# A change to a kernel

A Trainium2 kernel in raw Bass. Each change is traced through the code before it is run; then its result is given, and at the end why.

## The inputs

The reference program's inputs, by name, type and shape:

~~~text
x: float32 [4, 128, 512]
ctx_1024: float32 [4, 2048, 512]
_lenS2: int32 [4]
L0_xattn_Wq: float32 [512, 1024]
L0_xattn_Wk: float32 [512, 1024]
L0_xattn_Wv: float32 [512, 1024]
L0_xattn_Wo: float32 [1024, 512]
L0_xattn_q_norm_w: float32 [64]
L0_xattn_k_norm_w: float32 [64]
L0_attn_w_qkv: float32 [512, 3, 16, 64]
L0_attn_b_qkv: float32 [3, 16, 64]
L0_attn_w_out: float32 [16, 64, 512]
L0_attn_b_out: float32 [512]
L0_ffn_w_gate: float32 [1536, 512]
L0_ffn_w_up: float32 [1536, 512]
L0_ffn_w_down: float32 [512, 1536]
~~~

## The kernel

This version passes the check below. Parts that the changes do not touch are left out, as marked.

~~~python
from contextlib import ExitStack
import concourse.bass as bass
from concourse import mybir
F32 = mybir.dt.float32
F32R = mybir.dt.float32r
F16 = mybir.dt.float16
BF16 = mybir.dt.bfloat16
I32 = mybir.dt.int32
ALU = mybir.AluOpType
ACT = mybir.ActivationFunctionType
AX_X = mybir.AxisListType.X
ABSMAX = bass.bass_isa.ReduceOp.absmax
P = 128
B = 4
D = 512
KD = D // P
S = 2048
HEADS, HD = 16, 64
E = HEADS * HD
HH = 8
HALVES = HEADS // HH
CHUNK = 512
TILES = CHUNK // P
CHUNKS = S // CHUNK
UNITS = HALVES * B
GROUPS = HEADS // 2
PROJS = B * GROUPS * CHUNKS
PARTS = 2 * PROJS
SCORE_LAG, EXP_LAG, PV_LAG = 7, 15, 18
CTX_RAWS, KTS, VS, PROBS, PTS, QS = 4, 3, 11, 10, 3, 3
PIECES = 3 * 12
WGROUP = 4
W_FIRST, W_EVERY, W_BATCH = 2, 3, PIECES // B
SIDE_COLS = (0, 2, 1, 3, 4, 5)
DRAINED = 8 + 4 * len(SIDE_COLS)
SIDES = DRAINED + 8
S_FIRST, S_EVERY, S_BATCH = 5, 4, 14
X_AT = (-1, 11, 15, 19)
Q_LOAD = 5
BQK_AT = 52
X0_AT = (2, 4, 5)
Q_AT = {2: (0, 0), 18: (1, 0), 22: (2, 0), 26: (3, 0), 31: (0, 1), 35: (1, 1), 39: (2, 1), 43: (3, 1)}
Q_UNITS = list(Q_AT.values())
OUT_FIRST, NORM_AT, WO_FIRST = (258, 262, 266), (262, 266), 249
MIN_SCALE = 1e-12
ROUND = 1.5 * 2.0 ** 23
VW = HD + 1
FF = 1536
KF = FF // P
BLOCK = 32
LN_EPS = 1e-5
RMS_EPS = 1e-5
C_UP, W_UP = 256.0, 8192.0
CW = 1.0 / (C_UP * W_UP)
Q_UP, K_UP, V_UP, P_UP = 32.0, 1024.0, 16.0, 4096.0
W2_UP = 16.0
PE_TURNS = PARTS - 16
WARM_DRAIN, WARM_DOWN = 2, 44
LN_P_UP = 8.317766166719343
S_SCALE = 1.0 / (Q_UP * K_UP * 8.0)
NEG = -1e30
LOWEST = -3e38
def wait(eng, semaphore, value):
    if not isinstance(value, int) or value > 0:
        eng.wait_ge(semaphore, value)
def program(nc, x, ctx_t, lens, wq, wk, wv, wo, q_norm, k_norm, w_qkv, b_qkv, w_out, b_out,
            w_gate, w_up, w_down, out):
    with ExitStack() as whole:
        of_stage = [None, []]
        def sb(name, shape, dt, ctx=whole):
            return ctx.enter_context(nc.sbuf_tensor(name, shape, dt))
        def sems(ctx, names):
            handles = [nc.alloc_semaphore(n) for n in names.split()]
            if ctx is not of_stage[0]:
                of_stage[:] = [ctx, []]
                def give_back(held=of_stage[1]):
                    nc.clear_and_free_semaphores(held)
                    nc.all_engine_barrier()
                ctx.callback(give_back)
            of_stage[1].extend(handles)
            return handles
        pair = [whole.enter_context(nc.psum_tensor(f"pair{i}", [P, 4, 256], F32)) for i in range(2)]
        bank = [pair[i // 2][:, 2 * (i % 2):2 * (i % 2) + 2, :].rearrange("p a n -> p (a n)") for i in range(4)]
        bank += [whole.enter_context(nc.psum_tensor(f"bank{i}", [P, 512], F32)) for i in range(4, 8)]
        resid = sb("resid", [P, B, D], F32)
        q_kept = nc.dram_tensor("q_kept", [B, HALVES, P, 2, HH // 2, P], F16, kind="Internal").ap()
        w_kept = nc.dram_tensor("w_kept", [PIECES, P, 2 * D], F16, kind="Internal").ap()
# ... lines 88 to 90 left out
        side_kept = nc.dram_tensor("side_kept", [SIDES, P, 2 * D], F16, kind="Internal").ap()
# ... lines 92 to 119 left out
def project(nc, to, x_hi, x_lo, w_hi, w_lo, between=None):
    n = len(x_hi)
    for k in range(n):
        if between:
            between(k)
        nc.tensor.matmul(to, x_hi[k], w_hi[k], start=(k == 0), stop=False)
        nc.tensor.matmul(to, x_hi[k], w_lo[k], start=False, stop=False)
        mm = nc.tensor.matmul(to, x_lo[k], w_hi[k], start=False, stop=(k == n - 1))
    return mm
def cross_attention(nc, sems, sb, bank, g):
    with ExitStack() as c:
        half_neg, wkv_hi, wkv_lo, ctx_raw, ctx_hi, ctx_lo = (
            g[n] for n in ("half_neg", "wkv_hi", "wkv_lo", "ctx_raw", "ctx_hi", "ctx_lo"))
        resid, ot, xt, wo_at, w_qkv_at, side_kept, side_in, ot_in, xt_in, o_parts, bqk = (
            g[n] for n in ("resid", "ot", "xt", "wo_at", "w_qkv_at", "side_kept", "side_in", "ot_in", "xt_in", "o_parts", "bqk"))
        o_rec, o_n = g["o_rec"], g["o_n"]
        side_raw = [sb(f"side_raw{i}", [P, D], F32, c) for i in range(2)]
        side_parts = [sb(f"side_parts{i}", [P, 2, D], F16, c) for i in range(2)]
        ident, ident16 = g["ident"], g["ident16"]
        q_stack = sb("q_stack", [P, 2, HH, HD], F16, c)
        q_turned = ot[:, 1, 0, :, :].rearrange("p (a h) q -> p a h q", a=2)
        xt0 = [ot[:, 2 + i, :, :, :].rearrange("p a h q -> p (a h q)").rearrange("p (k s) -> p k s", k=KD) for i in range(2)]
        x_rows, x_parts = side_raw[0], side_parts[0]
        q_sq = side_raw[1][:, :].rearrange("p (h e) -> p h e", h=HH)
        q_raw = side_parts[1][:, :, :].rearrange("p a n -> p (a n)").bitcast(F32).rearrange("p (h e) -> p h e", h=HH)
        wq_at = [t[:, :, 6:8, :].rearrange("p k g n -> p k (g n)") for t in (wkv_hi, wkv_lo)]
        qk_norm = sb("qk_norm", [P, 2, HD], F32, c)
# ... lines 147 to 175 left out
        NB = D // BLOCK
        q_st = [sb(f"q_now{i}", [P, 2, P], F16, c) for i in range(QS)]
        w_raw = [sb(f"ffn_raw{i}", [P, NB, BLOCK], F32, c) for i in range(2)]
        w_parts = g["row_parts"]
        w_turned = [sb(f"ffn_turned{i}", [P, 2 * KD, P], F16, c) for i in range(2)]
        w_top, w_sc, w_inv = (sb(n, [P, NB], F32, c) for n in ("w_top", "w_sc", "w_inv"))
        w_up = [sb(f"w_up{i}", [P, NB], F32, c) for i in range(2)]
        xn = [w_raw[i][:, :, :].rearrange("p a i -> p (a i)") for i in range(2)]
        xn_parts = w_parts
        x_in = sems(c, " ".join(f"x_in{i}" for i in range(B)))
        xt0_in = sems(c, " ".join(f"xt0_in{i}" for i in range(B)))
        consts, norm_in, norm_done, stat0, agg0, v_eps0, rs0, x0_done, xh0_done, xl0_done = sems(
            c, "consts norm_in norm_done ln0_stat ln0_agg ln0_v_eps ln0_rs x0_done xh0_done xl0_done")
        qp_done, q_sq_done, q_ss_done, q_ms_done, q_rinv_done, q_rw_done, q_w_done, q_hi_done, q_lo_done = sems(
            c, "qp_done q_sq_done q_ss_done q_ms_done q_rinv_done q_rw_done q_w_done q_hi_done q_lo_done")
        q_turned_in = sems(c, "q_turned_in")[0]
        q_out = sems(c, "q_out0")[0]
# ... lines 193 to 195 left out
        bqk_in = sems(c, "bqk_in bqk_done")
        side_raw_in = sems(c, "side_raw_in0 side_raw_in1")
        side_kept_done = sems(c, "side_kept0 side_kept1")
        side_hi_done, side_lo_done = sems(c, "side_hi_done side_lo_done")
        q_in = sems(c, " ".join(f"q_in{i}" for i in range(QS)))
        w_in = sems(c, "ffn_in0 ffn_in1")
        w_kept_done = sems(c, "w_kept0 w_kept1")
        w_turned_in = sems(c, "w_turned0 w_turned1")
        w_top_done, w_sc_done, w_inv_done, w_up_done, w_div_done, w_int_done, w_deq_done, w_hi_done, w_lo_done = sems(
            c, "w_top_done w_sc_done w_inv_done w_up_done w_div_done w_int_done w_deq_done w_hi_done w_lo_done")
        zero_done = sems(c, "zero_done")[0]
        ctx_in = sems(c, " ".join(f"ctx_in{i}" for i in range(CTX_RAWS)))
# ... lines 208 to 216 left out
        p_done, p_hi_done, p_lo_done, pv_done, o_done = sems(c, "p_done p_hi_done p_lo_done pv_done o_done")
# ... lines 218 to 221 left out
        def k_of(d):
            return pair[d % 2][:, :, 0:2 * HD].rearrange("p t (h e) -> p t h e", h=2)
        def v_of(d):
            return pair[d % 2][:, :, 2 * HD:4 * HD].rearrange("p t (h e) -> p t h e", h=2)
        def part(lag, slot):
            n = slot - lag
            return n if 0 <= n < PARTS else None
        ITEMS = {-1: [("w", 0, 0), ("w", 1, 0)] + [("c", 0, t) for t in range(4)]}
# ... lines 230 to 244 left out
        def raw_of(j):
            return probs[j][:, :].rearrange("p (k s) -> p k s", k=KD) if j < PROBS else ctx_raw[(j - PROBS) % CTX_RAWS]
        def raw_in(j):
            n, i = divmod(j - PROBS, CTX_RAWS)
            return (first_in[j], 16) if j < PROBS else (ctx_in[i], 16 * (n + 1))
        def split(slot):
            return ITEMS.get(slot, [])
        def item_rows(item):
            kind, i, j = item
            if kind == "c":
                return g["ctx_t"][i * CHUNKS + j // TILES, j % TILES]
            if kind == "w":
                return g[("wk", "wv")[i]].rearrange("(k p) n -> p k n", p=P)[:, :, 2 * HD * j:2 * HD * (j + 1)]
            return g["wq"].rearrange("(k p) n -> p k n", p=P)[:, :, D * i + P * j:D * i + P * (j + 1)]
        def item_at(part, item):
            kind, i, j = item
            if kind == "c":
                return (ctx_hi, ctx_lo)[part][:, j, :, :]
            if kind == "w":
                return (wkv_hi, wkv_lo)[part][:, :, j, 2 * HD * i:2 * HD * (i + 1)]
            return wq_at[part][:, :, P * j:P * (j + 1)]
        def q_unit(lag, slot):
            return Q_UNITS.index(Q_AT[slot - lag]) if slot - lag in Q_AT else None
        def x_batch(lag, slot):
            return X_AT.index(slot - lag) if slot - lag in X_AT else None
        def pair_of_scores(slot):
            if slot == SCORE_LAG + 1:
                return 0
            d, odd = divmod(slot - SCORE_LAG, 2)
            return d if 0 < d < PROJS and not odd else None
        def scores_read(slot):
            if slot == SCORE_LAG + 2:
                return [0, 1]
            n = slot - SCORE_LAG - 1
            return [n] if 2 <= n < PARTS else []
        def head_of(n):
            return 2 * (n // 8) + n % 2
        LAST = PARTS + PV_LAG
        def whole_unit(lag, slot):
            n = part(PV_LAG + lag, slot)
            return n // 8 if n is not None and n % 8 == 7 and n < PARTS - 1 else None
        def batch_at(lag, slot):
            return NORM_AT.index(slot - lag) if slot - lag in NORM_AT else None
        def side(lag, slot):
            b, at = divmod(slot - lag, 2 * CHUNKS * GROUPS)
            j, at = divmod(at - S_FIRST, S_EVERY)
            return S_BATCH * (b - 1) + j if at == 0 and 0 <= j < S_BATCH and 1 <= b < B and S_BATCH * (b - 1) + j < SIDES else None
        def side_rows(j):
            if j < GROUPS:
                return g["wo"][j * P:(j + 1) * P, :]
            if j >= DRAINED:
                return g["w_out"][(j - DRAINED) * P:(j - DRAINED + 1) * P, :]
            n, k = SIDE_COLS[(j - GROUPS) // KD], (j - GROUPS) % KD
            return g["w_qkv"][k * P:(k + 1) * P, n * D:(n + 1) * D]
        def side_home(j):
            if j < GROUPS:
                return wo_at[:, :, j, :]
            n, k = SIDE_COLS[(j - GROUPS) // KD], (j - GROUPS) % KD
            return w_qkv_at[:, :, k, n * D:(n + 1) * D]
        def weight(lag, slot):
            b, at = divmod(slot - lag, 2 * CHUNKS * GROUPS)
            j, at = divmod(at - 2 * W_FIRST - (6 if b == 0 else 0), 2 * W_EVERY)
            return W_BATCH * b + j if at == 0 and 0 <= j < W_BATCH and 0 <= b < B else None
        def weight_rows(j):
            i, k = divmod(j, KF)
            if i < 2:
                return (g["w_gate"], g["w_up"])[i][k * P:(k + 1) * P, :]
            return g["w_down"][k // (KF // KD) * P:(k // (KF // KD) + 1) * P, k % (KF // KD) * D:(k % (KF // KD) + 1) * D]
        @block.sync
        def _(sp):
            def load(j):
                if j >= PROBS + CTX_RAWS:
                    sp.wait_ge(item_lo_done, j - CTX_RAWS + 1)
                sp.dma_start(raw_of(j), item_rows(item_list[j])).then_inc(raw_in(j)[0], 16)
# ... lines 319 to 325 left out
            for slot in range(-1, LAST):
# ... lines 327 to 334 left out
                    sp.wait_ge(p_lo_done, n + 1)
                    wait(sp, pv_done, n - PTS + 1)
                    sp.dma_start_transpose(pt[n % PTS][:, :, :],
                                           p_parts[n % PTS][:, :, :].rearrange("p a k -> p (a k)")).then_inc(pt_in[n % PTS], 16)
                d = slot // 2 - 2
                if slot % 2 == 0 and 0 <= d < PROJS:
                    sp.wait_ge(k_lo_done, d + 1)
                    if d >= KTS:
                        sp.wait_ge(s_done, d - KTS + 1)
                    sp.dma_start_transpose(kt[d % KTS][:, :, :],
                                           k_lh[d % 2][:, :, :].rearrange("p a n -> p (a n)")).then_inc(kt_in[d % 2], 16)
                for item in split(slot):
                    if PROBS + CTX_RAWS <= no[item] + CTX_RAWS < len(item_list):
                        load(no[item] + CTX_RAWS)
                if (b := x_batch(5 if slot > 5 else 0, slot)) is not None:
                    sp.wait_ge(xl0_done, b + 1)
                    for i in range(2):
                        sp.dma_start_transpose(xt0[i][:, :, b * P:(b + 1) * P], x_parts[:, i, :]).then_inc(xt0_in[b], 16)
                if (m := q_unit(5, slot)) is not None:
                    if m == 1:
                        sp.wait_ge(s_done, CHUNKS)
                    if m == 5:
                        sp.wait_ge(q_in[GROUPS // 2 % QS], 16 * (GROUPS // 2 // QS + 1))
                    sp.wait_ge(q_lo_done, m + 1)
                    wait(sp, q_out, 16 * m)
                    sp.dma_start_transpose(q_turned.rearrange("p a h q -> p (a h) q"),
                                           q_stack[:, :, :, :].rearrange("p a h e -> p (a h e)")).then_inc(q_turned_in, 16)
                if (m := q_unit(7, slot)) is not None:
                    sp.wait_ge(q_turned_in, 16 * (m + 1))
                    sp.dma_start(g["q_kept"][Q_UNITS[m][0], Q_UNITS[m][1]], q_turned).then_inc(q_out, 16)
                u, at = divmod(slot - Q_LOAD, 8)
                if at == 0 and 0 < u < B * GROUPS:
                    wait(sp, s_done, CHUNKS * (u - QS + 1))
                    b, group = u // GROUPS, u % GROUPS
                    if u == GROUPS // 2:
                        sp.wait_ge(q_turned_in, 16 * (Q_UNITS.index((0, 1)) + 1))
                        sp.dma_start(q_st[u % QS][:, :, :], q_turned[:, :, 0, :]).then_inc(q_in[u % QS], 16)
                    else:
                        sp.wait_ge(q_out, 16 * (Q_UNITS.index((b, group // 4)) + 1))
                        sp.dma_start(q_st[u % QS][:, :, :], g["q_kept"][b, group // 4][:, :, group % 4, :]
                                     ).then_inc(q_in[u % QS], 16)
                if (j := weight(0, slot)) is not None:
                    wait(sp, w_lo_done, j - 1)
                    sp.dma_start(w_raw[j % 2][:, :, :].rearrange("p a i -> p (a i)"), weight_rows(j)).then_inc(w_in[j % 2], 16)
                if (j := weight(10, slot)) is not None:
                    sp.wait_ge(w_lo_done, j + 1)
                    wait(sp, w_kept_done[j % 2], 16 * (j // 2))
                    sp.dma_start_transpose(w_turned[j % 2][:, :, :],
                                           w_parts[j % 2][:, :, :].rearrange("p a n -> p (a n)")).then_inc(w_turned_in[j % 2], 16)
                if (j := weight(13, slot)) is not None:
                    sp.wait_ge(w_turned_in[j % 2], 16 * (j // 2 + 1))
                    sp.dma_start(g["w_kept"][j], w_turned[j % 2][:, :, :].rearrange("p a i -> p (a i)")).then_inc(w_kept_done[j % 2], 16)
                if (j := side(0, slot)) is not None:
                    if j < 2:
                        sp.wait_ge(xl0_done, B)
                        sp.wait_ge(q_lo_done, len(Q_UNITS))
                    wait(sp, side_lo_done, j - 1)
                    sp.dma_start(side_raw[j % 2][:, :], side_rows(j)).then_inc(side_raw_in[j % 2], 16)
                if (j := side(4, slot)) is not None:
                    sp.wait_ge(side_lo_done, j + 1)
                    sp.dma_start(side_kept[j], side_parts[j % 2][:, :, :].rearrange("p a n -> p (a n)")).then_inc(
                        side_kept_done[j % 2], 16)
                if (u := whole_unit(4, slot)) is not None:
                    sp.wait_ge(ol_done, u + 1)
                    sp.dma_start_transpose(ot[:, u // GROUPS, :, u % GROUPS, :],
                                           o_parts[u % 2][:, :, :].rearrange("p a n -> p (a n)")).then_inc(ot_in[u % 2], 16)
                if (b := batch_at(5, slot)) is not None:
                    sp.wait_ge(item_lo_done, len(item_list))
                    sp.wait_ge(xl_done, b + 1)
                    sp.dma_start_transpose(xt[:, :, :, b * P:(b + 1) * P].rearrange("p a k s -> p (a k) s"),
                                           xn_parts[b % 2][:, :, :].rearrange("p a n -> p (a n)")).then_inc(xt_in[b], 16)
                if 0 <= (j := slot - WO_FIRST) < GROUPS:
                    if j == 0:
                        for i in range(2):
                            sp.wait_ge(side_kept_done[i], 16 * SIDES // 2)
                    sp.wait_ge(proj_done, PARTS - GROUPS + 1 + j)
                    sp.dma_start(side_home(j), side_kept[j].rearrange("p (a n) -> p a n", a=2)).then_inc(side_in[j // 4], 16)
                if slot == PARTS:
                    sp.wait_ge(proj_done, PARTS)
                for j in range(GROUPS + 2 * (slot - PARTS), GROUPS + 2 * (slot - PARTS) + 2):
                    if GROUPS <= j < DRAINED:
                        sp.dma_start(side_home(j), side_kept[j].rearrange("p (a n) -> p a n", a=2)).then_inc(side_in[j // 4], 16)
            for i in range(2):
                sp.wait_ge(w_kept_done[i], 16 * PIECES // 2)
        @block.gpsimd
        def _(pool):
            nc.gpsimd.memset(half_neg[:, :], -0.5).then_inc(consts, 1)
            nc.gpsimd.memset(k_sq[:, :, :, HD:HD + 1], (K_UP * CW) ** -2 * RMS_EPS).then_inc(consts, 1)
            pool.wait_ge(consts, 2)
            def x_root(b):
                pool.wait_ge(agg0, b + 1)
                nc.gpsimd.tensor_scalar(var_eps0[:, b:b + 1], mean_var0[:, b, 1:2], LN_EPS, None, ALU.add).then_inc(v_eps0, 1)
                pool.wait_ge(v_eps0, b + 1)
                nc.gpsimd.tensor_tensor(rstd0[:, b:b + 1], var_eps0[:, b:b + 1], half_neg[:, 0:1], ALU.pow).then_inc(rs0, 1)
            def x_low(b):
                pool.wait_ge(xh0_done, b + 1)
                nc.gpsimd.tensor_tensor(x_parts[:, 1, :], x_rows[:, :], x_parts[:, 0, :], ALU.subtract).then_inc(xl0_done, 1)
            nc.gpsimd.memset(zeros[:, :], 0.0).then_inc(zero_done, 1)
            nc.gpsimd.iota(key_no[:, :], [[1, CHUNK]], base=0, channel_multiplier=0,
                           allow_small_or_imprecise_dtypes=True).then_inc(ready, 1)
            for i in range(VS):
                nc.gpsimd.memset(v_hi[i][:, :, :, HD:VW], 1.0).then_inc(ready, 1)
                nc.gpsimd.memset(v_lo[i][:, :, :, HD:VW], 0.0).then_inc(ready, 1)
# ... lines 438 to 445 left out
            for slot in range(LAST):
# ... lines 447 to 473 left out
                if (b := x_batch(4, slot)) is not None and b:
                    x_low(b)
                if (j := weight(3, slot)) is not None:
                    pool.wait_ge(w_inv_done, j + 1)
                    pool.wait_ge(w_up_done, j + 1)
                    nc.gpsimd.tensor_tensor(w_raw[j % 2][:, :, :], w_raw[j % 2][:, :, :],
                                            w_inv[:, :].unsqueeze(2).to_broadcast([P, NB, BLOCK]), ALU.mult).then_inc(w_div_done, 1)
                if (j := weight(5, slot)) is not None:
                    pool.wait_ge(w_int_done, j + 1)
                    nc.gpsimd.tensor_tensor(w_raw[j % 2][:, :, :], w_raw[j % 2][:, :, :],
                                            w_up[j % 2][:, :].unsqueeze(2).to_broadcast([P, NB, BLOCK]), ALU.mult).then_inc(w_deq_done, 1)
                if (u := whole_unit(3, slot)) is not None:
# ... lines 486 to 498 left out
        def _(act):
            def item_high(item):
                n, (kind, i, j) = no[item], item
                act.wait_ge(*raw_in(n))
                if kind == "c" and i:
                    act.wait_ge(proj_done, 2 * CHUNKS * (GROUPS * i - 1) + j // 2 + 1)
                if kind == "w" and j >= 6:
                    act.wait_ge(qp_done, 2 * B)
                if kind == "q" and i:
                    act.wait_ge(qp_done, B)
                nc.scalar.activation(item_at(0, item), raw_of(n), ACT.Copy,
                                     scale=C_UP if kind == "c" else W_UP).then_inc(item_hi_done, 1)
            def x_high(b):
                act.wait_ge(x0_done, b + 1)
                if b:
                    act.wait_ge(xt0_in[b - 1], 32)
                nc.scalar.activation(x_parts[:, 0, :], x_rows[:, :], ACT.Copy).then_inc(xh0_done, 1)
            for slot in range(-1, LAST):
# ... lines 517 to 524 left out
                        act.wait_ge(ready, 1 + 2 * VS)
                    if d >= VS:
                        act.wait_ge(pv_done, 2 * (d - VS) + 2)
                    nc.scalar.activation(v_hi[d % VS][:, :, :, 0:HD], v_of(d), ACT.Copy,
                                         scale=V_UP * CW).then_inc(v_hi_done, 1)
                if (n := part(EXP_LAG, slot)) is not None:
                    act.wait_ge(neg_max_done, head_of(n) + 1)
                    nc.scalar.activation(probs[n % PROBS][:, :], probs[n % PROBS][:, :], ACT.Exp, scale=S_SCALE,
                                         bias=neg_max[head_of(n) % 4][:, 0:1]).then_inc(p_done, 1)
                for i, item in enumerate(split(slot)):
                    item_high(item)
                    if slot == -1 and i == X0_AT[2]:
                        x_high(0)
                if (b := x_batch(3, slot)) is not None and b:
                    x_high(b)
                if (m := q_unit(1, slot)) is not None:
                    act.wait_ge(qp_done, m + 1)
                    wait(act, q_w_done, m)
                    nc.scalar.activation(q_sq, q_bank[:, :].rearrange("p (h e) -> p h e", h=HH), ACT.Square,
                                         scale=1.0 / W_UP).then_inc(q_sq_done, 1)
                if (m := q_unit(4, slot)) is not None:
                    act.wait_ge(q_w_done, m + 1)
                    wait(act, q_turned_in, 16 * m)
                    nc.scalar.activation(q_stack[:, 0, :, :], q_raw, ACT.Copy).then_inc(q_hi_done, 1)
                if (n := part(EXP_LAG, slot)) is not None:
                    act.wait_ge(p_done, n + 1)
                    if n - PTS < PE_TURNS:
                        wait(act, pt_in[n % PTS], 16 * (n // PTS))
                    else:
                        act.wait_ge(pt_turned, n - PTS - PE_TURNS + 1)
                    nc.scalar.activation(p_parts[n % PTS][:, 0, :], probs[n % PROBS][:, :], ACT.Copy).then_inc(p_hi_done, 1)
                if slot % 2 == 1 and 0 <= d < PROJS:
                    act.wait_ge(k_n_done, d + 1)
                    wait(act, kt_in[d % 2], 16 * (d // 2))
                    nc.scalar.activation(k_lh[d % 2][:, 0, :], k_n[:, :, :, :].rearrange("p t h e -> p (t h e)"),
                                         ACT.Copy).then_inc(k_hi_done, 1)
                if (j := weight(7, slot)) is not None:
                    act.wait_ge(w_deq_done, j + 1)
                    wait(act, w_turned_in[j % 2], 16 * (j // 2))
                    nc.scalar.activation(w_parts[j % 2][:, 0, :], w_raw[j % 2][:, :, :].rearrange("p a i -> p (a i)"),
                                         ACT.Copy).then_inc(w_hi_done, 1)
                if (j := side(2, slot)) is not None:
                    act.wait_ge(side_raw_in[j % 2], 16 * (j // 2 + 1))
                    if j == 0:
                        act.wait_ge(xt0_in[B - 1], 32)
                    if j == 1:
                        act.wait_ge(q_lo_done, len(Q_UNITS))
                    wait(act, side_kept_done[j % 2], 16 * (j // 2))
                    nc.scalar.activation(side_parts[j % 2][:, 0, :], side_raw[j % 2][:, :], ACT.Copy,
                                         scale=W2_UP).then_inc(side_hi_done, 1)
                if (u := whole_unit(2, slot)) is not None:
                    act.wait_ge(o_done, u + 1)
                    wait(act, ot_in[u % 2], 16 * (u // 2))
                    nc.scalar.activation(o_parts[u % 2][:, 0, :], o_n[u % 2][:, :, :].rearrange("p h e -> p (h e)"),
                                         ACT.Copy).then_inc(oh_done, 1)
                if (b := batch_at(3, slot)) is not None:
                    act.wait_ge(xn_done, b + 1)
                    act.wait_ge(w_turned_in[b], 16 * PIECES // 2)
                    nc.scalar.activation(xn_parts[b % 2][:, 0, :], xn[b % 2], ACT.Copy).then_inc(xh_done, 1)
        @block.vector
        def _(dve):
            def item_low(item):
                n = no[item]
                dve.wait_ge(item_hi_done, n + 1)
                nc.vector.scalar_tensor_tensor(item_at(1, item), raw_of(n), C_UP if item[0] == "c" else W_UP,
                                               item_at(0, item), ALU.mult, ALU.subtract).then_inc(item_lo_done, 1)
            def x_moments(b):
                dve.wait_ge(x_in[b], 16)
                nc.vector.bn_stats(stats0[:, b, :], resid[:, b, :]).then_inc(stat0, 1)
                dve.wait_ge(stat0, b + 1)
                nc.vector.bn_aggr(mean_var0[:, b, :], stats0[:, b, :]).then_inc(agg0, 1)
            def x_normed(b):
                dve.wait_ge(rs0, b + 1)
                wait(dve, xl0_done, b)
                nc.vector.tensor_scalar(x_rows[:, :], resid[:, b, :], mean_var0[:, b, 0:1], rstd0[:, b:b + 1],
                                        ALU.subtract, ALU.mult).then_inc(x0_done, 1)
            def left_of_batches():
                dve.wait_ge(lens_in, 16)
                nc.vector.tensor_copy(lens_f[:, :], lens_i[:, :]).then_inc(lens_done, 1)
                dve.wait_ge(lens_done, 1)
                for k in range(CHUNKS):
                    nc.vector.tensor_scalar(left[:, :, k], lens_f[:, :], float(-CHUNK * k), None, ALU.add).then_inc(left_done, 1)
                dve.wait_ge(left_done, CHUNKS)
            for slot in range(-1, LAST):
# ... lines 609 to 683 left out
                if (m := q_unit(3, slot)) is not None:
                    dve.wait_ge(q_rw_done, m + 1)
                    wait(dve, q_lo_done, m)
                    nc.vector.tensor_tensor(q_raw, q_bank[:, :].rearrange("p (h e) -> p h e", h=HH), q_sq, ALU.mult).then_inc(q_w_done, 1)
                if (m := q_unit(4, slot)) is not None:
                    dve.wait_ge(q_hi_done, m + 1)
                    nc.vector.tensor_tensor(q_stack[:, 1, :, :], q_raw, q_stack[:, 0, :, :], ALU.subtract).then_inc(q_lo_done, 1)
                if (j := weight(2, slot)) is not None:
                    dve.wait_ge(w_in[j % 2], 16 * (j // 2 + 1))
                    wait(dve, w_sc_done, j)
                    nc.vector.tensor_reduce(w_top[:, :], w_raw[j % 2][:, :, :], AX_X, ALU.max,
                                            apply_absolute_value=True).then_inc(w_top_done, 1)
                    dve.wait_ge(w_top_done, j + 1)
# ... lines 697 to 703 left out
                    nc.vector.tensor_scalar(w_up[j % 2][:, :], w_sc[:, :], W_UP, None, ALU.mult).then_inc(w_up_done, 1)
                if (j := weight(4, slot)) is not None:
                    dve.wait_ge(w_div_done, j + 1)
                    nc.vector.tensor_scalar(w_raw[j % 2][:, :, :], w_raw[j % 2][:, :, :], ROUND, ROUND, ALU.add,
                                            ALU.subtract).then_inc(w_int_done, 1)
                if (j := weight(9, slot)) is not None:
                    dve.wait_ge(w_hi_done, j + 1)
                    nc.vector.tensor_tensor(w_parts[j % 2][:, 1, :], w_raw[j % 2][:, :, :].rearrange("p a i -> p (a i)"),
                                            w_parts[j % 2][:, 0, :], ALU.subtract).then_inc(w_lo_done, 1)
                if (n := part(EXP_LAG + 2, slot)) is not None and n >= PE_TURNS:
                    dve.wait_ge(pt_turned, n - PE_TURNS + 1)
                    dve.wait_ge(pv_done, n - PTS + 1)
                    nc.vector.tensor_copy(pt[n % PTS][:, :, :].rearrange("p a q -> p (a q)"),
                                          turned[n % 2]).then_inc(pt_copied, 1)
                if (j := side(3, slot)) is not None:
                    dve.wait_ge(side_hi_done, j + 1)
                    nc.vector.scalar_tensor_tensor(side_parts[j % 2][:, 1, :], side_raw[j % 2][:, :], W2_UP,
                                                   side_parts[j % 2][:, 0, :], ALU.mult, ALU.subtract).then_inc(side_lo_done, 1)
                if (b := batch_at(0, slot)) is not None:
                    dve.wait_ge(op_done, b + 1)
# ... lines 724 to 729 left out
                if (b := batch_at(2, slot)) is not None:
                    dve.wait_ge(rs, b + 1)
                    dve.wait_ge(w_lo_done, PIECES)
                    nc.vector.tensor_scalar(xn[b % 2], resid[:, b, :], mean_var[:, b, 0:1], rstd[:, b:b + 1],
                                            ALU.subtract, ALU.mult).then_inc(xn_done, 1)
        @block.tensor
        def _(pe):
# ... lines 737 to 758 left out
            for slot in range(LAST):
# ... lines 760 to 774 left out
                if (m := q_unit(0, slot)) is not None:
                    b, half = Q_UNITS[m]
                    pe.wait_ge(xt0_in[b], 32)
                    pe.wait_ge(item_lo_done, no["q", half, 3] + 1)
# ... lines 779 to 806 left out
                if (n := part(EXP_LAG + 2, slot)) is not None and n >= PE_TURNS:
                    pe.wait_ge(p_lo_done, n + 1)
                    if n == PE_TURNS:
                        pe.wait_ge(consts, 6)
                        pe.wait_ge(q_w_done, len(Q_UNITS))
                    if n == PE_TURNS + 1:
                        pe.wait_ge(k_n_done, PROJS)
# ... lines 814 to 819 left out
                if slot > PARTS:
                    values(slot)
                for b in range(len(OUT_FIRST)):
                    first = (slot - OUT_FIRST[b]) * 2
                    if not 0 <= first < GROUPS:
# ... lines 825 to 838 left out
def self_attention(nc, sems, sb, bank, g):
    with ExitStack() as c:
        resid, half_neg, x_tops, bqk, ident = (g[n] for n in ("resid", "half_neg", "x_tops", "bqk", "ident"))
        xt, ot, w, w_out_at, raws = (g[n] for n in ("xt", "ot", "w_qkv_at", "wo_at", "raws"))
        side_in, side_kept, ot_in, xt_in, wt_in = (g[n] for n in ("side_in", "side_kept", "ot_in", "xt_in", "wt_in"))
        HALF, TURNED = 2 * P, 11
        last_o, last_rec, last_parts = g["o_n"][1], g["o_rec"][1], g["o_parts"][1]
        last_new = bank[7][:, 0:2 * VW].rearrange("p (h v) -> p h v", h=2)
        NORMS = [("out", 2), ("out", 3)] + [("again", b) for b in range(B)]
        RING = ([("qk", 0, i) for i in range(7)] + [("out", 3)] + [("qk", 0, i) for i in range(7, 16)]
                + [("v", 0, n) for n in range(2)] + [("qk", 1, i) for i in range(16)]
                + [("v", b, n) for b in range(1, 4) for n in range(2)] + [("again", b) for b in range(4)])
        at = {key: n for n, key in enumerate(RING)}
        split_no = {key: sum(k[0] in ("qk", "v") for k in RING[:n + 1]) for n, key in enumerate(RING)}
        EARLY = at["qk", 1, 15] + 1
        RING_BANKS = [(6, 7, 0, 1)[n % 4] if n < EARLY else 6 + n % 2 for n in range(len(RING))]
        bank_free = [max([m + 1 for m in range(n) if RING_BANKS[m] == RING_BANKS[n]], default=0) for n in range(len(RING))]
        xn2 = raws[:, :].rearrange("p (b n) -> p b n", b=B)
        qk_hi, qk_lo = (sb(n, [P, HEADS, B * P], F16, c) for n in ("qk_hi", "qk_lo"))
# ... lines 858 to 872 left out
        rec = [sb(f"att_rec{i}", [P, 2, 4], F32, c) for i in range(2)]
        stats = sb("att_stats", [P, len(NORMS), 6], F32, c)
        mean_var = sb("att_mean_var", [P, len(NORMS), 2], F32, c)
        rstd, var_eps = (sb(n, [P, len(NORMS)], F32, c) for n in ("att_rstd", "att_var_eps"))
        ring_done, ring_hi, ring_free = sems(c, "ring_done ring_hi ring_free")
        bv_in, b_out_in, bv_hi_done, bv_lo_done, ready, zeroed, b_added, r2_done = sems(
# ... lines 879 to 883 left out
        s_done, max_done, neg_done, exp_done, ph_done, pl_done, pv_done = sems(
            c, "att_s att_max_done att_neg att_exp att_ph att_pl att_pv")
# ... lines 886 to 889 left out
        SCALE = 1.0 / (W2_UP * W2_UP * 8.0)
        block = c.enter_context(nc.Block())
        def bank_of(key):
            return bank[RING_BANKS[at[key]]]
        def score_bank(j):
            return bank[2 + 2 * (j % 2) + j // 2]
        @block.sync
        def _(sp):
# ... lines 898 to 900 left out
            def x_turned(m):
                sp.wait_ge(xl_done, m + 1)
                sp.dma_start_transpose(xt[:, :, :, (2 + m) * P:(3 + m) * P].rearrange("p a k s -> p (a k) s"),
                                       xn_parts[m][:, :, :].rearrange("p a n -> p (a n)")).then_inc(xt_in[2 + m], 16)
            def p_turned(n):
                sp.wait_ge(pl_done, n + 1)
                wait(sp, pv_done, n - TURNED + 1)
                sp.dma_start_transpose(pt[n % TURNED][:, :, :], p_parts[n % 3][:, :, :].rearrange("p a n -> p (a n)")).then_inc(
                    pt_in[n % 3], 16)
            def o_turned(n):
                sp.wait_ge(ol_done, n + 1)
                sp.dma_start_transpose(ots[n // 2][:, n % 2, :, :], o_parts[n % 2][:, :, :].rearrange("p a n -> p (a n)")
                                       ).then_inc(ots_in[n % 2], 16)
            def weights_turned(js):
                for j in js:
                    sp.dma_start(g["wt"][j], g["w_kept"][j].rearrange("p (a i) -> p a i", i=P)).then_inc(wt_in[j // WGROUP], 16)
            sp.wait_ge(last_lo_done, 1)
            sp.dma_start_transpose(ot[:, B - 1, :, GROUPS - 1, :], last_parts[:, :, :].rearrange("p a n -> p (a n)")).then_inc(ot_in[1], 16)
# ... lines 919 to 921 left out
            for j in range(GROUPS):
                sp.dma_start(w_out_at[:, :, j, :], side_kept[32 + j].rearrange("p (a n) -> p a n", a=2)).then_inc(w_out_in[j // 4], 16)
            for n in range(8):
                p_turned(n)
# ... lines 926 to 952 left out
            def bias_added(b):
                nc.gpsimd.tensor_tensor(resid[:, b, :], resid[:, b, :], b_out[:, :], ALU.add).then_inc(b_added, 1)
            def root(m):
                pool.wait_ge(agg, m + 1)
                nc.gpsimd.tensor_scalar(var_eps[:, m:m + 1], mean_var[:, m, 1:2], LN_EPS, None, ALU.add).then_inc(v_eps, 1)
                pool.wait_ge(v_eps, m + 1)
                nc.gpsimd.tensor_tensor(rstd[:, m:m + 1], var_eps[:, m:m + 1], half_neg[:, 0:1], ALU.pow).then_inc(rs, 1)
            def x_low(m):
                pool.wait_ge(xh_done, m + 1)
                nc.gpsimd.tensor_tensor(xn_parts[m][:, 1, :], xn[m][:, :], xn_parts[m][:, 0, :], ALU.subtract).then_inc(xl_done, 1)
            def p_low(n):
                pool.wait_ge(ph_done, n + 1)
                nc.gpsimd.tensor_tensor(p_parts[n % 3][:, 1, :], probs[n % 4][:, :, :].rearrange("p h k -> p (h k)"),
                                        p_parts[n % 3][:, 0, :], ALU.subtract).then_inc(pl_done, 1)
            def o_low(n):
                pool.wait_ge(oh_done, n + 1)
                nc.gpsimd.tensor_tensor(o_parts[n % 2][:, 1, :], o_n[n % 2][:, :, :].rearrange("p h e -> p (h e)"),
                                        o_parts[n % 2][:, 0, :], ALU.subtract).then_inc(ol_done, 1)
# ... lines 971 to 995 left out
            def placed(key):
                if at[key] == 1:
                    pe.wait_ge(last_o_done, 1)
                wait(pe, ring_free, bank_free[at[key]])
                return bank_of(key)
# ... lines 1001 to 1029 left out
            def out_projected(key, parts, weights):
                to = placed(key)
                for k in range(GROUPS):
                    hi, lo = parts(k)
                    nc.tensor.matmul(to[:, :], hi, weights[:, 0, k, :], start=(k == 0), stop=False)
                    nc.tensor.matmul(to[:, :], hi, weights[:, 1, k, :], start=False, stop=False)
                    mm = nc.tensor.matmul(to[:, :], lo, weights[:, 0, k, :], start=False, stop=(k == GROUPS - 1))
                mm.then_inc(ring_done, 1)
            def out(b):
                for i in range(2):
                    pe.wait_ge(ot_in[i], 16 * GROUPS // 2 * (b + 1))
                    pe.wait_ge(side_in[i], 64)
                out_projected(("out", b), lambda k: (ot[:, b, 0, k, :], ot[:, b, 1, k, :]), w_out_at)
            def again(b):
                for i in range(2):
                    pe.wait_ge(ots_in[i], 16 * (b + 1))
                    pe.wait_ge(w_out_in[i], 64)
                out_projected(("again", b), lambda k: (ots[b][:, k // 4, k % 4, :], ots[b][:, k // 4, 4 + k % 4, :]), w_out_at)
# ... lines 1048 to 1079 left out
            def rows_turned(b):
                pe.wait_ge(exp_done, 16 * B)
                pe.wait_ge(xn_done, 2 + b + 1)
                for k in range(KD):
                    nc.tensor.transpose(bank[2 + k][:, b * P:(b + 1) * P], xn2[:, b, k * P:(k + 1) * P], ident[:, :])
# ... lines 1085 to 1129 left out
            def high_qk(half, i):
                key, s = ("qk", half, i), slice(half * HALF, (half + 1) * HALF)
                act.wait_ge(ring_done, at[key] + 1)
                nc.scalar.activation(qk_hi[:, i, s], bank_of(key)[:, 0:HALF], ACT.Identity, bias=bqk[:, i:i + 1]).then_inc(ring_hi, 1)
            def high_v(b, n):
                key = ("v", b, n)
                act.wait_ge(ring_done, at[key] + 1)
                nc.scalar.activation(v_hi[:, b, 8 * n:8 * n + 8, 0:HD], bank_of(key)[:, :].rearrange("p (h e) -> p h e", h=8),
                                     ACT.Copy).then_inc(ring_hi, 1)
            def x_high(m):
                act.wait_ge(xn_done, m + 1)
                act.wait_ge(xt_in[m], 16)
                nc.scalar.activation(xn_parts[m][:, 0, :], xn[m][:, :], ACT.Copy).then_inc(xh_done, 1)
            def powers(n):
                act.wait_ge(neg_done, n + 1)
                wait(act, pl_done, n - 3)
                for i in range(4):
                    nc.scalar.activation(probs[n % 4][:, i, :], score_bank(n % 4)[:, i * P:(i + 1) * P], ACT.Exp, scale=SCALE,
                                         bias=neg_max[n % 2][:, i:i + 1]).then_inc(exp_done, 1)
                act.wait_ge(exp_done, 4 * (n + 1))
                wait(act, pt_in[n % 3], 16 * (n // 3))
                nc.scalar.activation(p_parts[n % 3][:, 0, :], probs[n % 4][:, :, :].rearrange("p h k -> p (h k)"),
                                     ACT.Copy).then_inc(ph_done, 1)
            def o_high(n):
                act.wait_ge(o_done, n + 1)
                wait(act, ots_in[n % 2], 16 * (n // 2))
                nc.scalar.activation(o_parts[n % 2][:, 0, :], o_n[n % 2][:, :, :].rearrange("p h e -> p (h e)"),
                                     ACT.Copy).then_inc(oh_done, 1)
# ... lines 1158 to 1203 left out
            def low_qk(half, i):
                key, s = ("qk", half, i), slice(half * HALF, (half + 1) * HALF)
                dve.wait_ge(ring_hi, split_no[key])
                nc.vector.scalar_tensor_tensor(qk_lo[:, i, s], bank_of(key)[:, 0:HALF], bqk[:, i:i + 1], qk_hi[:, i, s], ALU.add,
                                               ALU.subtract).then_inc(ring_free, 1)
            def low_v(b, n):
                key = ("v", b, n)
                dve.wait_ge(ring_hi, split_no[key])
                nc.vector.tensor_tensor(v_lo[:, b, 8 * n:8 * n + 8, 0:HD], bank_of(key)[:, :].rearrange("p (h e) -> p h e", h=8),
                                        v_hi[:, b, 8 * n:8 * n + 8, 0:HD], ALU.subtract).then_inc(ring_free, 1)
            def summed(key):
                b, m = key[1], NORMS.index(key)
                dve.wait_ge(ring_done, at[key] + 1)
                if key[0] == "again":
                    dve.wait_ge(b_added, b + 1)
                nc.vector.scalar_tensor_tensor(resid[:, b, :], bank_of(key)[:, :], 1.0 / (V_UP * W2_UP), resid[:, b, :], ALU.mult,
                                               ALU.add).then_inc(ring_free, 1)
                dve.wait_ge(ring_free, at[key] + 1)
                nc.vector.bn_stats(stats[:, m, :], resid[:, b, :]).then_inc(stat, 1)
                dve.wait_ge(stat, m + 1)
                nc.vector.bn_aggr(mean_var[:, m, :], stats[:, m, :]).then_inc(agg, 1)
            def normed(key):
                b, m = key[1], NORMS.index(key)
                dve.wait_ge(rs, m + 1)
                to = xn[m][:, :] if key[0] == "out" else xn2[:, b, :]
                if key == ("again", 0):
                    dve.wait_ge(ring_done, at["v", 3, 1] + 1)
                nc.vector.tensor_scalar(to, resid[:, b, :], mean_var[:, m, 0:1], rstd[:, m:m + 1], ALU.subtract,
                                        ALU.mult).then_inc(xn_done, 1)
                if key[0] == "again":
                    dve.wait_ge(xn_done, m + 1)
                    nc.vector.tensor_reduce(x_tops[:, b:b + 1], xn2[:, b, :], AX_X, ALU.max,
                                            apply_absolute_value=True).then_inc(top_done, 1)
            def maxed(n):
                dve.wait_ge(s_done, n // 2 + 1)
                wait(dve, neg_done, n - 1)
                nc.vector.tensor_reduce(q_max[n % 2][:, :], score_bank(n % 4)[:, :].rearrange("p (h k) -> p h k", h=4), AX_X,
                                        ALU.max).then_inc(max_done, 1)
                dve.wait_ge(max_done, n + 1)
                wait(dve, exp_done, 4 * (n - 1))
                nc.vector.tensor_scalar(neg_max[n % 2][:, :], q_max[n % 2][:, :], -SCALE, LN_P_UP, ALU.mult,
                                        ALU.add).then_inc(neg_done, 1)
            def divided(n):
                dve.wait_ge(pv_done, 2 * n + 2)
                wait(dve, o_done, n - 1)
                nc.vector.reciprocal(rec[n % 2][:, :, :], pv[:, :, :, HD]).then_inc(rec_done, 1)
                dve.wait_ge(rec_done, n + 1)
                wait(dve, ol_done, n - 1)
                nc.vector.tensor_tensor(o_n[n % 2][:, :, :].rearrange("p (h a) e -> p a h e", a=2), pv[:, :, :, 0:HD],
                                        rec[n % 2][:, :, :].unsqueeze(3).to_broadcast([P, 2, 4, HD]), ALU.mult).then_inc(o_done, 1)
# ... lines 1254 to 1315 left out
def bank_pair(pair):
    return pair[:, :, :].rearrange("p (a t) n -> p a (t n)", a=2)[:, :, 0:4 * VW].rearrange("p a (h v) -> p a h v", v=VW)
QMAX = 32767.0
def feed_forward(nc, sems, sb, bank, g, out):
    I16, U16 = mybir.dt.int16, mybir.dt.uint16
    UNIT = 1.0 / 65536.0
    X, GATE, ACTED, UP, PRODUCT = range(5)
    UP_ACT, UP_POOL = (3, 5, 6, 8, 9, 11), (4, 7, 10)
    KEPT_BY = (13, 13, 14, 14, 15, 16, 16, 17, 17, 18, 19, 19)
    with ExitStack() as c:
# ... lines 1326 to 1340 left out
        both = sb("both", [P, 1], F32, c)
# ... lines 1342 to 1356 left out
        def _(sp):
            for j in range(2 * KF, PIECES):
                n = j - 2 * KF
                sp.dma_start(wd[:, n % (KF // KD), :, :, n // (KF // KD), :].rearrange("p a k o -> p (a k) o"),
                             g["w_kept"][j].rearrange("p (a i) -> p a i", i=P)).then_inc(wt_in[j // WGROUP], 16)
            for b in range(B):
                sp.wait_ge(rows_done, b + 1)
                sp.dma_start(out[b], y[:, b, :]).then_inc(sent, 16)
            sp.wait_ge(sent, 16 * B)
        @block.gpsimd
        def _(pool):
            nc.gpsimd.memset(ones_row[:, :], 1.0).then_inc(ready, 1)
            for k in range(KF):
                pool.wait_ge(sig_done, k + 1)
                wait(pool, act_done, k - 1)
                nc.gpsimd.tensor_scalar(sig_i[k % 2][:, :], sig[k % 2][:, :], 65536.0, None, ALU.mult).then_inc(sigi_done, 1)
            pool.wait_ge(raw_done, 3)
            for k in UP_POOL:
                nc.gpsimd.tensor_scalar(up_i[:, k, :], up_raw[:, k, :], raw_inv[:, UP:UP + 1], None, ALU.mult).then_inc(up_pool, 1)
        @block.tensor
        def _(pe):
            def tops_turned(i):
                pe.wait_ge(mine_done, i + 1)
                nc.tensor.transpose(turned[0:1, 0:P], mine[:, i:i + 1], ident[:, :]).then_inc(tr_done, 1)
            def top_spread(i):
                pe.wait_ge(one_done, i + 1)
                nc.tensor.matmul(spread[:, i:i + 1], ones_row[0:1, :], one[0:1, i:i + 1], start=True, stop=True).then_inc(spread_done, 1)
            def between(m, k):
                if m == 0:
                    pe.wait_ge(x_done, k + 1)
                if (m, k) == (KF, 2):
                    tops_turned(GATE)
                if (m, k) == (KF + 1, 0):
                    top_spread(GATE)
                if (m, k) == (2 * KF - 2, 3):
                    tops_turned(ACTED)
                if (m, k) == (2 * KF - 1, 1):
                    top_spread(ACTED)
# ... lines 1395 to 1423 left out
        def _(act):
            def kept(m):
                act.wait_ge(y_done, m + 1)
                nc.scalar.activation((gate_raw, up_raw)[m // KF][:, m % KF, :], ring[m % 4][:, :], ACT.Copy,
                                     scale=1.0 / W_UP).then_inc(kept_done, 1)
            def gate_int(k):
                nc.scalar.activation(gate_i[:, k, :], gate_raw[:, k, :], ACT.Copy, scale=raw_inv[:, GATE:GATE + 1]).then_inc(gate_done, 1)
# ... lines 1431 to 1447 left out
            def acted_int(k):
                nc.scalar.activation(gate_i[:, k, :], gate_raw[:, k, :], ACT.Copy, scale=raw_inv[:, ACTED:ACTED + 1]).then_inc(gi_done, 1)
# ... lines 1450 to 1453 left out
            for i, k in enumerate(UP_ACT):
                nc.scalar.activation(up_i[:, k, :], up_raw[:, k, :], ACT.Copy, scale=raw_inv[:, UP:UP + 1]).then_inc(up_act, 1)
                for after in range(k + 1, UP_ACT[i + 1] + 1 if i + 1 < len(UP_ACT) else KF):
                    acted_int(after)
            act.wait_ge(raw_done, 4)
# ... lines 1459 to 1462 left out
            def top_of_all(i):
                dve.wait_ge(tr_done, i + 1)
                nc.vector.tensor_reduce(one[0:1, i:i + 1], turned[0:1, 0:P], AX_X, ALU.max).then_inc(one_done, 1)
                dve.wait_ge(spread_done, i + 1)
            def scaled(i, times):
                nc.vector.tensor_scalar(scale[:, i:i + 1], spread[:, i:i + 1], times, MIN_SCALE, ALU.mult, ALU.max).then_inc(scale_done, 1)
                dve.wait_ge(scale_done, i + 1)
                nc.vector.reciprocal(inv[:, i:i + 1], scale[:, i:i + 1]).then_inc(inv_done, 1)
                dve.wait_ge(inv_done, i + 1)
            def raw_inverse(i, times):
                nc.vector.tensor_scalar(raw_inv[:, i:i + 1], inv[:, i:i + 1], times, None, ALU.mult).then_inc(raw_done, 1)
            def top(to, src, done):
                nc.vector.tensor_reduce(to, src, AX_X, ALU.max, apply_absolute_value=True).then_inc(done, 1)
# ... lines 1476 to 1488 left out
            def top_of_raw(m):
                dve.wait_ge(kept_done, m + 1)
                top(tops[:, m // KF, m % KF:m % KF + 1], (gate_raw, up_raw)[m // KF][:, m % KF, :], tops_done)
# ... lines 1492 to 1525 left out
            def top_of_product(k):
                dve.wait_ge(prod_done, k + 1)
                top(tops[:, 3, k:k + 1], gate_raw[:, k, :], t4_done)
# ... lines 1529 to 1559 left out
_OUTS = [((4, 128, 512), "float32")]
def kernel(**inputs):
# ... lines 1562 to 1565 left out
    def whole(name):
        return _np.ascontiguousarray(inputs[name])
# ... lines 1568 to 1579 left out
    args = [nc.dram_tensor(f"in_{n}_dram", a.shape, _mybir.dt.from_np(a.dtype), kind="ExternalInput").ap()
            for n, a in laid.items()]
    for i, (shape, dtype) in enumerate(_OUTS):
        args.append(nc.dram_tensor(f"out_{i}_dram", shape, _mybir.dt.from_np(_np.dtype(dtype)), kind="ExternalOutput").ap())
# ... lines 1584 to 1587 left out
~~~

## The check

Each version is built for the chip and then run in the instruction-level simulator with its race detector on. The run must end, and the outputs must be finite and agree with the reference within bounds. A version can fail by a data race, a semaphore race, a deadlock, NaN or inf, wrong values, a read of memory that it has not written, or a refusal by the build. The simulator fills memory that was never written with NaN and refuses most reads of bytes that still belong to an earlier tile.

## Change 1, to the kernel above

~~~diff
--- before.py
+++ after.py
@@ -373,17 +373,6 @@
                         sp.wait_ge(q_out, 16 * (Q_UNITS.index((b, group // 4)) + 1))
                         sp.dma_start(q_st[u % QS][:, :, :], g["q_kept"][b, group // 4][:, :, group % 4, :]
                                      ).then_inc(q_in[u % QS], 16)
-                if (j := weight(0, slot)) is not None:
-                    wait(sp, w_lo_done, j - 1)
-                    sp.dma_start(w_raw[j % 2][:, :, :].rearrange("p a i -> p (a i)"), weight_rows(j)).then_inc(w_in[j % 2], 16)
-                if (j := weight(10, slot)) is not None:
-                    sp.wait_ge(w_lo_done, j + 1)
-                    wait(sp, w_kept_done[j % 2], 16 * (j // 2))
-                    sp.dma_start_transpose(w_turned[j % 2][:, :, :],
-                                           w_parts[j % 2][:, :, :].rearrange("p a n -> p (a n)")).then_inc(w_turned_in[j % 2], 16)
-                if (j := weight(13, slot)) is not None:
-                    sp.wait_ge(w_turned_in[j % 2], 16 * (j // 2 + 1))
-                    sp.dma_start(g["w_kept"][j], w_turned[j % 2][:, :, :].rearrange("p a i -> p (a i)")).then_inc(w_kept_done[j % 2], 16)
                 if (j := side(0, slot)) is not None:
                     if j < 2:
                         sp.wait_ge(xl0_done, B)
@@ -563,6 +552,17 @@
                     wait(act, w_turned_in[j % 2], 16 * (j // 2))
                     nc.scalar.activation(w_parts[j % 2][:, 0, :], w_raw[j % 2][:, :, :].rearrange("p a i -> p (a i)"),
                                          ACT.Copy).then_inc(w_hi_done, 1)
+                if (j := weight(0, slot)) is not None:
+                    wait(act, w_lo_done, j - 1)
+                    nc.scalar.dma_start(w_raw[j % 2][:, :, :].rearrange("p a i -> p (a i)"), weight_rows(j)).then_inc(w_in[j % 2], 16)
+                if (j := weight(10, slot)) is not None:
+                    act.wait_ge(w_lo_done, j + 1)
+                    wait(act, w_kept_done[j % 2], 16 * (j // 2))
+                    nc.scalar.dma_start_transpose(w_turned[j % 2][:, :, :],
+                                           w_parts[j % 2][:, :, :].rearrange("p a n -> p (a n)")).then_inc(w_turned_in[j % 2], 16)
+                if (j := weight(13, slot)) is not None:
+                    act.wait_ge(w_turned_in[j % 2], 16 * (j // 2 + 1))
+                    nc.scalar.dma_start(g["w_kept"][j], w_turned[j % 2][:, :, :].rearrange("p a i -> p (a i)")).then_inc(w_kept_done[j % 2], 16)
                 if (j := side(2, slot)) is not None:
                     act.wait_ge(side_raw_in[j % 2], 16 * (j // 2 + 1))
                     if j == 0:
~~~

### Trace

1. Hunk by hunk.
 - Hunk 1 removes three blocks from the sync loop: `weight(0, slot)`, which loads `w_raw[j % 2]` and increments `w_in[j % 2]`; `weight(10, slot)`, which transposes `w_parts[j % 2]` into `w_turned[j % 2]` and increments `w_turned_in`; and `weight(13, slot)`, which stores to `w_kept[j]` and increments `w_kept_done`. Their waits on `w_lo_done`, `w_kept_done` and `w_turned_in` leave SP with them.
 - Hunk 2 adds the same three blocks to the ScalarE loop, after the `weight(7, slot)` copy and before `side(2, slot)`. Shapes, buffers and increments are unchanged. Each wait is now `act`.

2. Trip numbers. `weight` subtracts `2 * W_FIRST`, plus 6 for b = 0, and steps by 6.
 - For b = 0, j = 0..8 start at slots 10, 16, ..., 58. For b = 1, j = 9..17 start at 68, ..., 116. For b = 3, j = 27..35 start at 196, ..., 244.
 - The ScalarE loop is `range(-1, LAST)` with LAST = 256 + 18 = 274. The last store is at slot 257, so all 36 pieces are issued.
 - At slot -1, `divmod(-1, 64)` gives b = -1, and `0 <= b` excludes it.

3. Can the load overwrite `w_raw` while it is still in use?
 - Piece j = 2 at slot 22 executes `wait(act, w_lo_done, 1)`, which means piece 0 is finished.
 - The chain for piece 0 runs `w_in`, reduce, `w_inv_done`/`w_up_done`, `w_div_done`, `w_int_done`, `w_deq_done`, `w_hi_done`, `w_lo_done`. The last reader is the DVE subtract, which increments `w_lo_done`. ScalarE's own read ends with `w_hi_done`, and DVE waits for it with `dve.wait_ge(w_hi_done, j + 1)`.
 - The middle trip j = 18, slot 132, waits for 17, so piece 16 is through. The last, j = 35, waits for 34, so piece 33 is through.
 - Every earlier access to that half precedes the load.

4. Is `w_parts` complete, and safe, at the new transpose?
 - Piece 0 at slot 20 executes `act.wait_ge(w_lo_done, 1)`. That covers the DVE write to half 1, and through `w_hi_done` ScalarE's own write to half 0. ScalarE's queue order is therefore not what protects the DMA source.
 - The next writer of `w_parts[0]` is the copy for j = 2 at slot 22 + 7 = 29. It waits `w_turned_in[0]` for 16 * 1, the full count of piece 0's transpose.
 - At j = 35, slot 251, the wait is 16 * 17 on index 1, which is the seventeen earlier odd pieces. This closes on semaphores.

5. Is `w_turned` free, and is the store reading finished data?
 - The transpose of j = 2 at slot 32 waits `w_kept_done[0]` for 16. The store of piece 0 was issued at slot 23 on the same engine.
 - The store of piece 0 waits `w_turned_in[0]` for 16. For j = 35 it waits 16 * 18 = 288, reached only with the eighteenth odd transpose. A transpose two pieces later cannot fill the count early: j = 2 is transposed at slot 32, after the slot-23 wait in ScalarE's program.
 - The Trainium skill's DMA page warns that one semaphore shared by two DMAs in flight can be met by the wrong increments. For `w_in[0]`, the piece 2 load follows `w_lo_done` 1, which follows DVE's wait for piece 0's 16. For `w_kept_done[0]`, the piece 2 store needs the piece 2 transpose, which waited for 16. No two users of one semaphore are in flight together.

6. Could ScalarE now block something that its own wait needs?
 - The longest new wait is `w_lo_done` j + 1 at s + 10. DVE supplies it in slot s + 9, needing ScalarE's copy from s + 7, already issued.
 - At slot 23 the order on ScalarE is copy of j = 1 (16 + 7), then store of j = 0. The copy needs `w_deq_done` 2 from the Pool at slot 21. It does not need the store.
 - The load at slot s precedes DVE's `w_in` wait at s + 2. The load for piece 2 needs `w_lo_done` 1, from slot 19.
 - In a shared slot, the exp and both high copies of p and k stand before the moved blocks, so same-slot consumers of these are already served. `side(2)` and `whole_unit(2)` come after, but their consumers are at lags 3 and 4 or later on DVE, Pool and SP.
 - Some DVE, Pool and PE lines are left out. In the printed ones no slot s + 9 producer of `w_lo_done` waits on a ScalarE act of s + 10 or later. No cycle is found.

7. Which remaining waits relied on SP having issued these DMAs?
 - SP ends with `sp.wait_ge(w_kept_done[i], 16 * PIECES // 2)`, that is 288. ScalarE issues the last even store, j = 34, at slot 238 + 13 = 251, and the last odd one at 257. The wait is met, and it still orders the DRAM writes before `weights_turned` and the feed-forward reads of `w_kept`.
 - At slot 265, `batch_at(3)` waits `w_turned_in[0]` for 288 before `xn_parts[0]` is written; index 1 follows at 269. All transposes were issued by slot 254.
 - `xn` overwrites `w_raw` only after `w_lo_done` = 36. The clears come at the stage end, after SP's final wait and DVE's waits on `w_in`.

8. Are the operands legal for ScalarE's queue?
 - The load is F32 to F32, the store F16 to F16, so there is no cast. The transpose is 2-byte, 128 partitions, into SBUF.
 - The Trainium skill's DMA page allows plain copies and DMA transposes from SP or ACT. Descriptor counts do not change with the issuer.

9. What of the two transposing streams now present?
 - SP still issues `sp.dma_start_transpose(pt[n % PTS]...)` up to PE_TURNS, and transposes of `k_lh`, `q_stack`, `o_parts` and `x_parts`. ScalarE issues `w_turned` transposes at slots 20, 26, ..., 254. Nothing makes either wait for the other's completion count. At slot 32, SP's p transpose and ScalarE's piece 2 transpose can be in flight together.
 - The Trainium skill's DMA page says such overlap silently corrupts both destinations on trn2, with both semaphores reaching their counts. On silicon this is a real fault.
 - Do the two streams share bytes? `w_turned` and `w_parts` are disjoint from `pt`, `p_parts`, `kt`, `k_lh`, `ot` and `o_parts` in the printed declarations, so no pair of accesses to one address lacks an order. The Trainium skill does not say that a simulator reproduces crossbar interleaving. A check that tests addresses, semaphores and values has nothing printed here to catch, unless it models the crossbar too.

10. Weighing. Memory reuse, counts, stage end and legality close. The riskiest moved access is the transpose reading `w_parts[j % 2]`, closed by `act.wait_ge(w_lo_done, j + 1)` and, for the next write, by `wait(act, w_turned_in[j % 2], 16 * (j // 2))`. The one open hazard is step 9's overlap of SP and ACT transposes. It would probably surface as a reported race if the checker knows of it. The forecast is a pass in the simulator, with substantial doubt from that hazard, and a kernel that is unsafe on the chip.

Verdict before the run: it passes the check (chance of passing: 58 in 100).

### Result

The version failed with a data race.

~~~text
RaceCondition: Serialization hazard (transpose DMA then transpose DMA): the earlier instruction completes at semaphore $223 >= 32 and engine Activation has only waited for $223 >= 16 when the current instruction issues; two descriptor streams (different issuing engines or SWDGE queues) may have crossbar transposes in flight at the same time. On trn2 both complete with status ok while whole source rows can land in the wrong columns of both destinations. Make that engine wait for the value the earlier instruction completes at, its full completion count: a smaller count, or waiting only until the earlier instruction has issued, is not enough.
Earlier instruction:
I-146 :  SP DmaTransposeAnt wait:S[pv_done]>=1 out=[dt.float16@pt0_set:[[1024, 128], [128, 8], [1, 128]]] in=[dt.float16@p_parts0_set:[[1024, 128], [1, 1024]]] tile_src_rows=16 tile_src_cols=128  update:S[pt_in0]+=16
Current instruction:
I-3410 : ACT DmaTransposeAnt wait:S[w_lo_done]>=1 out=[dt.float16@ffn_turned0_set:[[1024, 128], [128, 8], [1, 128]]] in=[dt.float16@row_parts0_set:[[1024, 128], [1, 1024]]] tile_src_rows=16 tile_src_cols=128  update:S[w_turned0]+=16
~~~

## Trying a fix

Step 9 found this fault. The earlier transpose is n = 3, whose `pt_in0` ($223) completes at 32; Activation had waited only for 16 when piece 0's transpose issued. The repair returns only the transpose to SP's single stream; loads and stores stay on ScalarE.

~~~diff
--- before.py
+++ after.py
@@ -374,4 +374,9 @@
                         sp.dma_start(q_st[u % QS][:, :, :], g["q_kept"][b, group // 4][:, :, group % 4, :]
                                      ).then_inc(q_in[u % QS], 16)
+                if (j := weight(10, slot)) is not None:
+                    sp.wait_ge(w_lo_done, j + 1)
+                    wait(sp, w_kept_done[j % 2], 16 * (j // 2))
+                    sp.dma_start_transpose(w_turned[j % 2][:, :, :],
+                                           w_parts[j % 2][:, :, :].rearrange("p a n -> p (a n)")).then_inc(w_turned_in[j % 2], 16)
                 if (j := side(0, slot)) is not None:
                     if j < 2:
@@ -556,9 +561,4 @@
                     wait(act, w_lo_done, j - 1)
                     nc.scalar.dma_start(w_raw[j % 2][:, :, :].rearrange("p a i -> p (a i)"), weight_rows(j)).then_inc(w_in[j % 2], 16)
-                if (j := weight(10, slot)) is not None:
-                    act.wait_ge(w_lo_done, j + 1)
-                    wait(act, w_kept_done[j % 2], 16 * (j // 2))
-                    nc.scalar.dma_start_transpose(w_turned[j % 2][:, :, :],
-                                           w_parts[j % 2][:, :, :].rearrange("p a n -> p (a n)")).then_inc(w_turned_in[j % 2], 16)
                 if (j := weight(13, slot)) is not None:
                     act.wait_ge(w_turned_in[j % 2], 16 * (j // 2 + 1))
~~~

All printed transposes issue from SP again, so no second stream remains. The store on ScalarE waits for `w_turned_in`, and SP's transpose two pieces later waits for that store through `w_kept_done`, so buffers and counts stay ordered. The new risk is a cycle between SP and ScalarE: SP at s + 10 needs the store of j - 2 from slot s + 1, and ScalarE at s + 13 needs SP's s + 10. Both point backwards, so a pass is likely. Chance of passing: 93 in 100.

The patched version passed the check.

The run confirms that the moved transpose alone set off the failure and, though the patched version was not run on a chip, the patch cures the fault: SP is again the stage's only printed source of DMA transposes. It gives up that part of the change; the weight loads and stores stay on ScalarE. Keeping the transpose there would have needed waits for full counts in both directions. No other printed place needs the same mending.

## Why change 1 failed

The Trainium skill's DMA page decides the case: the later of two transposing streams has to wait for the earlier stream's full completion count. Before the change every printed DMA transpose of the stage was issued from SP, one stream, so no such wait was owed. Plain DMAs beside a transpose need nothing. A chip is exposed too: the page records silent corruption measured on trn2. This kernel was not run there.

The trace in hindsight. Step 9 found the fault and then let it go: "has nothing printed here to catch, unless it models the crossbar too". It assumed, unchecked, that the check compares only addresses, semaphores and values. Whether the later stream has waited for a full count is itself a semaphore condition, and the printed waits violate it. Step 10 kept the hazard open and still forecast a pass.

Step 9 also says "Nothing makes either wait for the other's completion count". That is too broad: ScalarE waits on `pt_in` and `kt_in` before it reuses buffers, but these waits trail the newest SP transpose. For `pt_in[0]`, ScalarE asks for 16 at slot 18 (n = 3) and for 32 only at slot 21 (n = 6), while its first transpose stands at slot 20. Setting these slots side by side would have shown the gap.

Step 9 also calls the buffers disjoint "in the printed declarations", but those of `pt`, `p_parts`, `kt`, `k_lh`, `ot`, `o_parts` and `row_parts` are left out, so the printed code does not show it. The point does not bear on this fault: two transposing streams can corrupt each other even when their buffers are disjoint.

Step 8 holds on the legality of each issuer, but it settles nothing about the pair. Steps 3 to 5 hold on buffer reuse, which the patched version still relies on for its loads and stores.

To carry over. When a change moves a DMA transpose to another issuing engine, list the transposes left on the old one and check that the later stream waits for their full completion counts; buffer-reuse waits that trail by a ring depth do not supply this.
